# A change to a kernel

A Trainium2 kernel in raw Bass. Each change is traced through the code before it is run; then its result is given, and at the end why.

## The inputs

From the reference program:

~~~python
kernel_name = 'mk_adaln_ffn_d2_seqx_r8_ce3ab3'
~~~

The reference program's inputs, by name, type and shape:

~~~text
x: float32 [4, 256, 256]
fside_BxSx1_0: float32 [4, 256, 1]
cond_2048: float32 [4, 256]
L0_ffn_w_gate: float32 [1024, 256]
L0_ffn_w_up: float32 [1024, 256]
L0_ffn_w_down: float32 [256, 1024]
L1_cond_W_ih: float32 [256, 768]
L1_cond_W_hh: float32 [256, 768]
L1_cond_b_ih: float32 [768]
L1_cond_b_hh: float32 [768]
L1_ffn_w_gate: float32 [1024, 256]
L1_ffn_w_up: float32 [1024, 256]
L1_ffn_w_down: float32 [256, 1024]
L1_ffn_ln_weight: float32 [1024]
~~~

## The kernel

This version passes the check below. Parts that the changes do not touch are left out, as marked.

~~~python
from contextlib import ExitStack
import concourse.bass as bass
from concourse import mybir
F32 = mybir.dt.float32
F16 = mybir.dt.float16
BF16 = mybir.dt.bfloat16
FP8 = mybir.dt.float8e4
I32 = mybir.dt.int32
I16 = mybir.dt.int16
ALU = mybir.AluOpType
ACT = mybir.ActivationFunctionType
AX = mybir.AxisListType
ABSMAX = bass.bass_isa.ReduceOp.absmax
RADD = bass.bass_isa.ReduceOp.add
P = 128
# ... lines 16 to 19 left out
STEPS = 32
# ... lines 21 to 37 left out
):
    B, T, H = x.shape
    I = w0_gate.shape[0]
    G = w_ih.shape[1]
    NJ = T // P
    KC = H // P
    IC = I // P
    ROW = NJ * H
    NBLK = T // STEPS
# ... lines 47 to 49 left out
    with ExitStack() as ctx:
        def sb(name, shape, dt):
            return ctx.enter_context(nc.sbuf_tensor(name, shape, dt))
        def psum(name, cols):
            return ctx.enter_context(nc.psum_tensor(name, [P, cols], F32))
        def sem(name):
            return ctx.enter_context(nc.semaphore(name))
# ... lines 57 to 61 left out
        w1 = [sb(f"w1_{n}", [P, 2 * I], F32) for n in "gud"]
        wih = sb("wih", [P, KC, G], F32)
# ... lines 64 to 66 left out
        identb = sb("identb", [P, P], BF16)
# ... lines 68 to 72 left out
        nhalf = sb("nhalf", [P, 16], F32)
# ... lines 74 to 82 left out
        khi = sb("khi", [P, B, ROW], I16)
        klo = sb("klo", [P, B, ROW], I16)
# ... lines 85 to 91 stand in the diff
        eq = sb("eq", [P, B, ROW], BF16)
        rank = klo[:, :, :].bitcast(F16).rearrange("p b (j f) -> p b j f", j=NJ)
        need = sb("need", [P, B], F32)
        left = sb("left", [P, NJ, B], F32)
# ... lines 96 to 101 left out
        wm = w1
        wq = [sb(f"wq{n}", [P, 2 * I], BF16) for n in range(3)]
# ... lines 104 to 110 stand in the diff
        me = sb("me", [P, NMX], F32)
        mr = sb("mr", [P, NMX], F32)
        y8 = sb("y8", [P, I], FP8)
        yc = sb("yc", [P, I], BF16)
# ... lines 115 to 120 left out
        x1T = bigE[:, :].rearrange("p (c k n) -> p c k n", c=KC, k=NBLK)
# ... lines 122 to 126 left out
        whs = whh
        whi = sb("whi", [P, KC, G], F16)
        wlo = sb("wlo", [P, KC, G], F16)
        idS = sb("idS", [P, P], BF16)
        bias = sb("bias", [P, 6], F32)
        bhn = sb("bhn", [P, 3, KC], BF16)
        bhr = sb("bhr", [P, 2, KC], F32)
# ... lines 134 to 141 stand in the diff
        nrow = sb("nrow", [P, GC, 4], F32)
        rrow = sb("rrow", [P, GC, 3], F32)
        npre = sb("npre", [P, GC, 3], F32)
        wabs = cond_bc[:, :, :].rearrange("p b f -> p (b f)").bitcast(BF16)
        wsum = sb("wsum", [P, 3], F32)
        wtot = sb("wtot", [P, 3], F32)
        wmean = sb("wmean", [P, 3], F32)
# ... lines 149 to 162 left out
        hqT = sb("hqT", [P, KC, P], BF16)
# ... lines 164 to 172 left out
        x1k = sb("x1k", [P, H], F32)
# ... lines 174 to 177 left out
        negz = sb("negz", [P, 4], F32)
        psA = psum("psA", 1024)
        psB = psum("psB", 1024)
        pk = [psum(f"pk{n}", 512) for n in range(4)]
# ... lines 182 to 184 left out
        w1_in = [sem(f"w1_in{n}") for n in range(3)]
        wih_in, whh_in, lnw_in = sem("wih_in"), sem("whh_in"), sem("lnw_in")
        const0, const_ok = sem("const0"), sem("const_ok")
        cols_ps, cols_ok = sem("cols_ps"), sem("cols_ok")
# ... lines 189 to 195 stand in the diff
            sem(n) for n in ("rank_ok", "pref_ps", "need_ok", "left_ok", "tie_ok", "sel_ok"))
        mxp_ok, we_ok, wrnd_ok, wr_ok, wq_ok = (
            sem(n) for n in ("mxp_ok", "we_ok", "wrnd_ok", "wr_ok", "wq_ok"))
        w0t_ps, w0t_ok = sem("w0t_ps"), sem("w0t_ok")
        selT_ps, selT_ok, selblk_ok, g0_ps, u0_ps, sig0_ok, gs0_ok, inter_ok = (
            sem(n) for n in ("selT_ps", "selT_ok", "selblk_ok", "g0_ps", "u0_ps", "sig0_ok", "gs0_ok", "inter_ok"))
        ma_ok, me_ok, mr_ok, y8_ok, yc_ok, ms_ok, iq_ok = (
            sem(n) for n in ("ma_ok", "me_ok", "mr_ok", "y8_ok", "yc_ok", "ms_ok", "iq_ok"))
        iqT_ps, iqT_ok, x1_ps, x1_ok = (sem(n) for n in ("iqT_ps", "iqT_ok", "x1_ps", "x1_ok"))
        gmax_ok, gmax2_ok, gred_ok, gexp_ok, gsc_ok, gs_ok, gsi_ok = (
            sem(n) for n in ("gmax_ok", "gmax2_ok", "gred_ok", "gexp_ok", "gsc_ok", "gs_ok", "gsi_ok"))
        whs_ok, whi_ok, wlo_ok, idS_ok, bias_ok, ginit, h0s_ok = (
            sem(n) for n in ("whs_ok", "whi_ok", "wlo_ok", "idS_ok", "bias_ok", "ginit", "h0s_ok"))
        gi_ps, gx_ok, gihi_ok, gy_ok, gimid_ok, gi_ok = (
# ... lines 210 to 212 left out
        wsum_ok, wtot_ok, wmean_ok, wsc_ok, w1m_ok, w1q_ok, w1t_ps, w1t_ok = (
            sem(n) for n in ("wsum_ok", "wtot_ok", "wmean_ok", "wsc_ok", "w1m_ok", "w1q_ok", "w1t_ps", "w1t_ok"))
# ... lines 215 to 218 left out
        coef_ok, vdiv_ok, vrec_ok, vscale_ok, vrnd_ok, vq_ok, vqT_ps, vqT_ok, x1k_ps, x1k_ok, y_ps, res_ok = (
            sem(n) for n in ("coef_ok", "vdiv_ok", "vrec_ok", "vscale_ok", "vrnd_ok", "vq_ok", "vqT_ps", "vqT_ok", "x1k_ps", "x1k_ok", "y_ps", "res_ok"))
        out_ok = sem("out_ok")
        kl_ok, bhn_ok, x1blk_ok, va_ok, cout_ok, cm_ok, hblk_ok, mrs_ok, ms16_ok = (
            sem(n) for n in ("kl_ok", "bhn_ok", "x1blk_ok", "va_ok", "cout_ok", "cm_ok", "hblk_ok", "mrs_ok", "ms16_ok"))
        ghalf0, grow_ok = sem("ghalf0"), sem("grow_ok")
        def wait(eng, s, n):
            if not (isinstance(n, int) and n == 0):
                eng.wait_ge(s, n)
# ... lines 228 to 236 left out
        def wchunk_src(w, n, c, i):
            if n < 2:
                k, o = i // 2, i % 2
                at = (2 * c + o) * H + k * P
            else:
                at = c * 512 + i * P
            return w[:, at:at + P]
        def wchunk_dst(wT, n, c):
            if n < 2:
                return wT[:, :, 2 * c * P:2 * (c + 1) * P]
            return wT[:, 4 * (c % 2):4 * (c % 2) + 4, (c // 2) * P:(c // 2 + 1) * P]
        w0T = [w0gT, w0uT, w0dT]
        w1T = [w1gT, w1uT, w1dT]
# ... lines 250 to 259 stand in the diff
            else:
                v = g[:, par, :, 2 * GC + 1:4 * GC:2]
# ... lines 262 to 297 left out
        def _(pool):
# ... lines 299 to 322 left out
            for n in range(3):
                pool.wait_ge(we_ok, n + 1)
                nc.gpsimd.tensor_tensor(wn[n][:, :], wn[n][:, :], wm[n][:, :], ALU.add).then_inc(wrnd_ok, 1)
                pool.wait_ge(wrnd_ok, n + 1)
                nc.gpsimd.tensor_tensor(wn[n][:, :], wn[n][:, :], wm[n][:, :], ALU.subtract).then_inc(wr_ok, 1)
# ... lines 328 to 338 stand in the diff
                                              bhn[:, k, c:c + 1].unsqueeze(2).broadcast_to([P, STEPS, B])).then_inc(ginit, 1)
            def copy_mask(tile):
                wait(pool, u0_ps, tile * 2)
                nc.gpsimd.tensor_copy(selblk[:, :, :], selT[:, :, bass.ds(tile, 1), :].rearrange("p c k n -> p c (k n)")
                                      ).then_inc(selblk_ok, 1)
# ... lines 344 to 353 left out
            def ffn0_dequant(tile, half):
                sl, bl = slice(512 * half, 512 * half + 512), slice(16 * half, 16 * half + 16)
                pool.wait_ge(ms16_ok, tile + 1)
                pool.wait_ge(yc_ok, tile * 2 + (half + 1))
                if not half:
                    wait(pool, iqT_ps, tile)
                nc.gpsimd.tensor_tensor(blocks(iq[:, sl]), blocks(yc[:, sl]), over_blocks(ms16[:, bl]),
                                        ALU.mult).then_inc(iq_ok, 1)
            def ln_weight(blk, half):
# ... lines 363 to 369 stand in the diff
                    wait(pool, hT_ps, done)
                    pool.wait_ge(h32_ok, blk * STEPS)
                    nc.gpsimd.tensor_copy(x1blk[:, :, :], x1T[:, :, bass.ds(done, 1), :].rearrange("p c k n -> p c (k n)")
# ... lines 373 to 380 stand in the diff
                    nc.gpsimd.tensor_tensor(c_u[:, :], c_inv[:, :], wmean[:, 1:2], ALU.mult).then_inc(fcoef_ok, 1)
                    pool.wait_ge(fcoef_ok, done * 8 + 2)
                    nc.gpsimd.tensor_tensor(c_gu[:, :], c_g[:, :], c_u[:, :], ALU.mult).then_inc(fcoef_ok, 1)
                    pool.wait_ge(fcoef_ok, done * 8 + 3)
# ... lines 385 to 395 stand in the diff
                pool.wait_ge(ssq_ok, done * 2 + 2)
                nc.gpsimd.tensor_tensor(c_ss[:, :], ssq[:, 0:1], ssq[:, 1:2], ALU.add).then_inc(fcoef_ok, 1)
                pool.wait_ge(fcoef_ok, done * 8 + 5)
# ... lines 399 to 407 left out
                pool.wait_ge(coef_ok, done + 1)
                pool.wait_ge(vamax_ok, done + 1)
                nc.gpsimd.tensor_tensor(c_va[:, :], c_norm[:, :], c_vamax[:, :], ALU.mult).then_inc(va_ok, 1)
                pool.wait_ge(vrec_ok, done + 1)
# ... lines 412 to 424 stand in the diff
                pool_block(i * 2 + 2, 1, True, True)
            pool_block(NBLK - 1, 0, False, True)
            pool_block(NBLK, 1, False, True)
        @block.scalar
        def _(act):
# ... lines 430 to 432 left out
            nc.scalar.copy(cols[:, :], pk[3][:, 0:28]).then_inc(cols_ok, 1)
            for b in range(B):
                act.wait_ge(nrmax_ok, b + 1)
# ... lines 436 to 441 stand in the diff
            for s in range(2):
                with act.Fori(0, 16) as i:
# ... lines 444 to 463 stand in the diff
                    nc.scalar.copy(selT[:, c, 4 * j:4 * j + 4, :].rearrange("p k (b u) -> p b k u", b=B),
                                   pk[j][:, 256 * c:256 * c + 256].bitcast(BF16).rearrange("p (b k u) -> p b k u", b=B, k=4)
                                   ).then_inc(selT_ok, 1)
# ... lines 467 to 470 left out
            def act_gi(u, nblk):
# ... lines 472 to 490 stand in the diff
                if u == 3:
# ... lines 492 to 522 stand in the diff
                if u in W1_STEP:
                    c = W1_STEP.index(u)
                    act.wait_ge(wsc_ok, 1)
                    wait(act, w1q_ok, c)
# ... lines 527 to 536 left out
            def act_block(blk, ffn0, ffn1):
                for u in range(STEPS):
# ... lines 539 to 542 left out
                    if ffn1:
                        act_ffn(u, blk - 1)
                    else:
                        act_w1(u)
# ... lines 547 to 557 stand in the diff
                act_block(i * 2 + 2, True, True)
            act_block(NBLK - 1, False, True)
# ... lines 560 to 562 left out
        def _(pe):
# ... lines 564 to 566 left out
            def count(n, g, masks, waits):
                for b in (2 * g, 2 * g + 1):
                    pe.wait_ge(masks, waits + (b % 2 + 1))
                    for c in range(4):
                        mm = nc.tensor.matmul(psA_bank[g][:, b % 2:b % 2 + 1], masks_of[masks][:, b, c * P:(c + 1) * P],
# ... lines 572 to 580 left out
            for j in range(NJ):
                for c in range(KC):
                    for b in range(B):
                        mm = nc.tensor.transpose(pk[2 * j + c][:, b * P:(b + 1) * P], xs[:, b, j, c * P:(c + 1) * P], ident[:, :])
            mm.then_inc(xT_ps, 1)
            pe.wait_ge(const_ok, 43)
            for s in range(2):
# ... lines 588 to 611 stand in the diff
                    for c in range(KC):
# ... lines 613 to 654 stand in the diff
            def pe_ffn(u, blk):
                if u == 1:
                    pe.wait_ge(hblk_ok, blk + 1)
                    for c in range(KC):
# ... lines 659 to 694 stand in the diff
                    mm.then_inc(x1k_ps, 1)
            def pe_w1(u):
                if u - 2 in W1_STEP:
                    c = W1_STEP.index(u - 2)
                    pe.wait_ge(w1q_ok, c + 1)
                    for i in range(4):
                        src = wchunk_src(w1q[:, c % 2, :], c // 4, 0, i)
                        mm = nc.tensor.transpose(psA_bank[c % 2][:, 64 * i:64 * i + 64].bitcast(BF16), src, identb[:, :])
# ... lines 703 to 740 left out
            def pe_preload(t, par, u):
# ... lines 742 to 746 left out
                preload_n(par, u)
            def pe_block(blk, par, ffn0, ffn1):
                for u in range(STEPS):
# ... lines 750 to 756 stand in the diff
                    else:
                        pe_w1(u)
                    if u < STEPS - 1:
# ... lines 760 to 773 stand in the diff
            preload_r(0, 0)
# ... lines 775 to 784 left out
        def _(dve):
            v = nc.vector
            for b in range(B):
# ... lines 788 to 794 stand in the diff
                for j in range(NJ):
                    v.tensor_scalar(st[:, b, j, :], cond_bc[:, b, :], cols[:, NJ * b + j:NJ * b + j + 1], H ** -0.5,
# ... lines 797 to 835 left out
                v.tensor_scalar(wm[n][:, :], wm[n][:, :], 0.25, 1.5 * 2.0 ** 22, ALU.max, ALU.mult).then_inc(we_ok, 1)
# ... lines 837 to 879 stand in the diff
            for b in range(B):
                v.tensor_scalar(kdist[:, b, :], khi[:, b, :], thr[0][:, b:b + 1], 65536.0, ALU.subtract, ALU.mult).then_inc(kd_ok, 1)
# ... lines 882 to 949 left out
            dve.wait_ge(h0s_ok, 1)
# ... lines 951 to 993 stand in the diff
            def dve_gi(u, mid, nblk, par):
                k, gate = {(g, a): (a, GI_DVE[g]) for g in GI_DVE for a in range(4)}.get((u, int(not mid)), (None, None))
                if k is None:
                    k, gate = {(g + 1, a): (a + 2, GI_DVE[g]) for g in GI_DVE for a in range(2)}.get((u, int(not mid)), (None, None))
# ... lines 998 to 1004 stand in the diff
                elif k == 1:
                    dve.wait_ge(gihi_ok, n + 1)
                    v.tensor_tensor(yv, xv, g3[0], ALU.subtract).then_inc(gy_ok, 1)
# ... lines 1008 to 1025 left out
            def dve_ffn(u, mid, blk):
                at = 2 * u + (not mid)
                if at == 3:
                    dve.wait_ge(hT_ps, blk + 1)
                    v.tensor_reduce(c_amax[:, :], psB_bank[0][:, 0:H], AX.X, ALU.max, apply_absolute_value=True).then_inc(ha_ok, 1)
                if at == 4:
                    dve.wait_ge(ha_ok, blk + 1)
                    v.tensor_scalar(c_inv[:, :], c_amax[:, :], 1e-5, 1.0 / 127.0, ALU.max, ALU.mult).then_inc(hdiv_ok, 1)
# ... lines 1034 to 1072 stand in the diff
                    dve.wait_ge(x1k_ok, blk + 1)
                    v.scalar_tensor_tensor(res[:, :], psB_bank[1][:, 0:H], c_out[:, :], x1k[:, :], ALU.mult, ALU.add).then_inc(res_ok, 1)
            def dve_slot(u, mid, blk, par, ffn0, ffn1):
# ... lines 1076 to 1082 left out
            def dve_block(blk, par, ffn0, ffn1):
                for u in range(STEPS):
# ... lines 1085 to 1098 left out
                    v.tensor_tensor(part[:, 1, :, 3], hnew[:, 3::4], part[:, 0, :, 3], ALU.subtract).then_inc(hlo_ok, 1)
                    v.tensor_copy(nrow[:, :, 1], hnew[:, 2::4]).then_inc(hprev_ok, 1)
                    dve_slot(u, False, blk, par, ffn0, ffn1)
# ... lines 1102 to 1107 stand in the diff
            dve.wait_ge(lnw_in, 16)
            dve_block(0, 0, True, False)
            with dve.Fori(0, NBLK // 2 - 1) as i:
# ... lines 1111 to 1137 left out
~~~

## The check

Each version is built for the chip and then run in the instruction-level simulator with its race detector on. The run must end, and the outputs must be finite and agree with the reference within bounds. A version can fail by a data race, a semaphore race, a deadlock, NaN or inf, wrong values, a read of memory that it has not written, or a refusal by the build. The simulator fills memory that was never written with NaN and refuses most reads of bytes that still belong to an earlier tile. The race detector takes semaphore waits and drains, with what follows from them, as order. Queue order serves between TensorE's matmuls and transposes, except in the row-tile case below; on another engine it does not order a compute instruction's write after an earlier compute instruction's read, whatever the distance. It also counts as data races, when nothing orders them, two engines on one PSUM bank and 32-partition quadrant, reads included; two matmuls from different row tiles of one tiling mode into one bank and quadrant; and two Pool instructions in which different Q7 cores both read or both write the same 16 partitions, the cores being counted from each operand's start partition. A wait on an engine's compute instruction covers its earlier compute instructions. Most reads of SBUF or PSUM bytes last written under another tensor's name are refused, padding included.

## Change 1, to the kernel above

~~~diff
--- before.py
+++ after.py
@@ -85,7 +85,7 @@
         klamp = khi
         hit = sb("hit", [P, B, ROW], BF16)
         cnt_sb = sb("cnt_sb", [P, B], F16)
-        cand = [sb(f"cand{s}", [P, B], F32) for s in range(2)]
+        low = [sb(f"low{s}", [P, B], F32) for s in range(2)]
         sg = [sb(f"sg{s}", [P, B], F32) for s in range(2)]
         thr = [sb(f"thr{s}", [P, B], F32) for s in range(2)]
         gt = sb("gt", [P, B, ROW], BF16)
@@ -104,7 +104,7 @@
         w0gT = sb("w0gT", [P, KC, I], BF16)
         w0uT = sb("w0uT", [P, KC, I], BF16)
         w0dT = sb("w0dT", [P, IC, H], BF16)
-        selT = sb("selT", [P, KC, NBLK, P], BF16)
+        selT = sb("selT", [P, KC, NBLK + 1, P], BF16)
         selblk = sb("selblk", [P, KC, P], BF16)
         inter = bigA[:, 0:I]
         ma = sb("ma", [P, NMX], F32)
@@ -134,8 +134,8 @@
         h0s = sb("h0s", [P, GC], F32)
         gi = [w0[k // 2][:, I * (k % 2):I * (k % 2 + 1)].bitcast(BF16).rearrange("p (a u g) -> p a u g", a=2, u=STEPS)
               for k in range(3)]
-        gx = sb("gx", [P, KC, P], F32)
-        gy = sb("gy", [P, KC, P], F32)
+        gx = sb("gx", [P, 3, KC, P], F32)
+        gy = sb("gy", [P, 3, KC, P], F32)
         hist = bigS[:, :].rearrange("p (a u g) -> p a u g", a=2, u=STEPS)
         hpart = sb("hpart", [P, 2, 2, GC, 4], F16)
         zrow = sb("zrow", [P, GC, 4], F32)
@@ -189,7 +189,7 @@
         nrmax_ok, exp_ok, st_ok, rinv_ok, adj_ok = (sem(n) for n in ("nrmax_ok", "exp_ok", "st_ok", "rinv_ok", "adj_ok"))
         flip_ok, key_ok, khi_ok, klo_ok = (sem(n) for n in ("flip_ok", "key_ok", "khi_ok", "klo_ok"))
         hit_ok, part_ps, part_sb, total_ps = (sem(n) for n in ("hit_ok", "part_ps", "part_sb", "total_ps"))
-        cand_ok, sg_ok, thr_ok = (sem(n) for n in ("cand_ok", "sg_ok", "thr_ok"))
+        low_ok0, low_ok, sg_ok, thr_ok = (sem(n) for n in ("low_ok0", "low_ok", "sg_ok", "thr_ok"))
         xT_ps, xT_ok = sem("xT_ps"), sem("xT_ok")
         kd_ok, kd2_ok, gt_ok, eq_ok = (sem(n) for n in ("kd_ok", "kd2_ok", "gt_ok", "eq_ok"))
         rank_ok, pref_ps, need_ok, left_ok, tie_ok, sel_ok = (
@@ -250,10 +250,11 @@
         psA_bank = [psA[:, 0:512], psA[:, 512:1024]]
         psB_bank = [psB[:, 0:512], psB[:, 512:1024]]
         ps_r, ps_z, ps_n, ps_gi = pk
-        GI_PE = {19: 0, 20: 1, 25: 2, 26: 3, 27: 4, 28: 5}
-        GI_ACT = {21: 0, 26: 1, 28: 2}
-        GI_DVE = {22: 0, 27: 1, 29: 2}
-        W1_STEP = [7, 8, 9, 10, 11, 12, 13, 16, 19, 22, 23, 24]
+        GI_PE = {24: (0, 1), 25: (2,), 26: (3,), 27: (4,), 28: (5,)}
+        GI_ACT = {24: 0, 26: 1, 28: 2}
+        GI_DVE = {25: 0, 27: 1, 29: 2}
+        gi_bank = [ps_gi, psA_bank[0], ps_gi]
+        W1_STEP = [7, 8, 9, 10, 11, 12, 13, 14, 21, 27, 28, 29]
         def gi_pair(g, par, gate):
             if gate < 2:
                 v = g[:, par, :, gate * GC:(gate + 1) * GC]
@@ -328,11 +329,16 @@
                 pool.wait_ge(wr_ok, n + 1)
                 nc.gpsimd.tensor_tensor(blocks(wq[n][:, :]), blocks(wn[n][:, :]), over_blocks(mxs[:, n, :]),
                                         ALU.mult).then_inc(wq_ok, 1)
+            pool.wait_ge(wsum_ok, 3)
+            nc.gpsimd.partition_all_reduce(wtot[:, :], wsum[:, :], P, RADD).then_inc(wtot_ok, 1)
+            pool.wait_ge(wtot_ok, 1)
+            nc.gpsimd.tensor_scalar(wmean[:, :], wtot[:, :], 1.0 / (I * H), 1e-5, ALU.mult, ALU.max).then_inc(wmean_ok, 1)
+            nc.gpsimd.memset(selT[:, :, NBLK, :], 0.0).then_inc(wmean_ok, 1)
             pool.wait_ge(gmax2_ok, 1)
             nc.gpsimd.partition_all_reduce(gred[:, :], gmax[:, :], P, ABSMAX).then_inc(gred_ok, 1)
-            pool.wait_ge(bhn_ok, 3)
-            for k in range(3):
-                for par in range(2):
+            def n_bias(par):
+                pool.wait_ge(bhn_ok, 3)
+                for k in range(3):
                     for c in range(KC):
                         at = 2 * GC + 2 * B * c
                         nc.gpsimd.tensor_copy(gi[k][:, par, :, at:at + 2 * B:2],
@@ -363,7 +369,7 @@
                 sl = slice(512 * half, 512 * half + 512)
                 pool.wait_ge(hu_ok, blk * 4 + 2 * (half + 1))
                 nc.gpsimd.tensor_tensor(hv[:, sl], hg[:, sl], lnw[:, sl], ALU.mult).then_inc(hv_ok, 1)
-            def pool_block(blk, par, ffn0, ffn1):
+            def pool_block(blk, par, ffn0, ffn1, more=True):
                 tile, done = blk + 1, blk - 1
                 if ffn1:
                     wait(pool, x1k_ps, done)
@@ -373,8 +379,6 @@
                                           ).then_inc(x1blk_ok, 1)
                     nc.gpsimd.tensor_copy(hblk[:, :, :, :].rearrange("p c b u -> p (c b) u"),
                                           hist[:, par, :, :].rearrange("p u (g e) -> p g u e", e=4)[:, :, :, 2]).then_inc(hblk_ok, 1)
-                if ffn0:
-                    copy_mask(tile)
                 if ffn1:
                     pool.wait_ge(hdiv_ok, done + 1)
                     nc.gpsimd.tensor_tensor(c_g[:, :], c_inv[:, :], wmean[:, 0:1], ALU.mult).then_inc(fcoef_ok, 1)
@@ -385,11 +389,13 @@
                     nc.gpsimd.tensor_tensor(c_gu2[:, :], c_gu[:, :], c_gu[:, :], ALU.mult).then_inc(fcoef_ok, 1)
                 if ffn0:
                     ffn0_scale(tile)
-                    ffn0_dequant(tile, 0)
                 if ffn1:
                     ln_weight(done, 0)
                 if ffn0:
+                    ffn0_dequant(tile, 0)
                     ffn0_dequant(tile, 1)
+                    if more:
+                        copy_mask(tile + 1)
                 if not ffn1:
                     return
                 ln_weight(done, 1)
@@ -412,13 +418,11 @@
                 nc.gpsimd.tensor_tensor(c_vrnd[:, :], c_norm[:, :], c_vs[:, :], ALU.mult).then_inc(vscale_ok, 1)
                 nc.gpsimd.tensor_tensor(c_out[:, :], c_vinv[:, :], wmean[:, 2:3], ALU.mult).then_inc(cout_ok, 1)
             pool.wait_ge(selT_ok, 2)
+            copy_mask(0)
+            n_bias(0)
+            pool.wait_ge(selT_ok, 4)
             pool_block(-1, 1, True, False)
-            pool.wait_ge(wsum_ok, 3)
-            nc.gpsimd.partition_all_reduce(wtot[:, :], wsum[:, :], P, RADD).then_inc(wtot_ok, 1)
-            pool.wait_ge(wtot_ok, 1)
-            nc.gpsimd.tensor_scalar(wmean[:, :], wtot[:, :], 1.0 / (I * H), 1e-5, ALU.mult, ALU.max).then_inc(wmean_ok, 1)
-            pool.wait_ge(wmean_ok, 1)
-            pool.wait_ge(selT_ok, 4)
+            n_bias(1)
             pool_block(0, 1, True, False)
             with pool.Fori(0, NBLK // 2 - 1) as i:
                 pool_block(i * 2 + 1, 0, True, True)
@@ -436,6 +440,12 @@
                 for j in range(NJ):
                     nc.scalar.activation(expx[:, b, j, :], xs[:, b, j, :], ACT.Exp, bias=nrmax[:, b, j:j + 1],
                                          accum_out=rsum[:, b, j:j + 1]).then_inc(exp_ok, 1)
+            act.wait_ge(xT_ps, 1)
+            act.wait_ge(klo_ok, B)
+            for j in range(NJ):
+                for c in range(KC):
+                    nc.scalar.copy(x1T[:, c, 4 * j:4 * j + 4, :].rearrange("p k (b u) -> p b k u", b=B),
+                                   pk[2 * j + c][:, :].rearrange("p (b k u) -> p b k u", b=B, k=4)).then_inc(xT_ok, 1)
             def part_copy(n, g):
                 act.wait_ge(part_ps, n + 1)
                 nc.scalar.copy(cnt_sb[:, 2 * g:2 * g + 2], psA_bank[g][:, 0:2]).then_inc(part_sb, 1)
@@ -444,20 +454,17 @@
                     for g in range(2):
                         part_copy(i * 2 + (32 * s + g), g)
                 if not s:
-                    for j in range(NJ):
-                        for c in range(KC):
-                            act.wait_ge(xT_ps, 1)
-                            nc.scalar.copy(x1T[:, c, 4 * j:4 * j + 4, :].rearrange("p k (b u) -> p b k u", b=B),
-                                           pk[2 * j + c][:, :].rearrange("p (b k u) -> p b k u", b=B, k=4)).then_inc(xT_ok, 1)
-            for n in range(3):
-                for c in range(4):
-                    act.wait_ge(w0t_ps, 4 * n + c + 1)
-                    nc.scalar.copy(wchunk_dst(w0T[n], n, c), pk[(4 * n + c) % 2][:, 0:256].bitcast(BF16)
-                                   .rearrange("p (a b) -> p a b", a=(2 if n < 2 else 4))).then_inc(w0t_ok, 1)
+                    for n in range(3):
+                        for c in range(4):
+                            act.wait_ge(w0t_ps, 4 * n + c + 1)
+                            nc.scalar.copy(wchunk_dst(w0T[n], n, c), pk[(4 * n + c) % 4][:, 0:256].bitcast(BF16)
+                                           .rearrange("p (a b) -> p a b", a=(2 if n < 2 else 4))).then_inc(w0t_ok, 1)
             for g in range(2):
                 part_copy(64 + g, g)
-            act.wait_ge(whs_ok, 1)
-            nc.scalar.copy(whi[:, :, :], whs[:, :, :]).then_inc(whi_ok, 1)
+            for n in range(3):
+                act.wait_ge(w1_in[n], 16)
+                wait(act, wsum_ok, n)
+                nc.scalar.activation(wabs[:, :], w1[n][:, :], ACT.Abs, accum_out=wsum[:, n:n + 1]).then_inc(wsum_ok, 1)
             for j in range(NJ):
                 act.wait_ge(selT_ps, j + 1)
                 for c in range(KC):
@@ -472,19 +479,20 @@
                 if u in GI_ACT:
                     gate = GI_ACT[u]
                     act.wait_ge(gi_ps, nblk * 6 + (2 * gate + 2))
-                    wait(act, gi_ok, nblk * 3 + gate)
+                    if not (isinstance(nblk, int) and nblk == 0):
+                        act.wait_ge(gi_ok, nblk * 3 + (gate - 2))
                     for c in range(KC):
                         m = KC * gate + c
-                        nc.scalar.activation(gx[:, c, :], ps_gi[:, P * c:P * (c + 1)], ACT.Identity,
+                        nc.scalar.activation(gx[:, gate, c, :], gi_bank[gate][:, P * c:P * (c + 1)], ACT.Identity,
                                              bias=bias[:, m:m + 1]).then_inc(gx_ok, 1)
             def act_ffn0(u, tile):
-                if u in (2, 5):
-                    half = int(u == 5)
+                if u in (2, 6):
+                    half = int(u == 6)
                     act.wait_ge(g0_ps, tile * 2 + (half + 1))
                     if half:
                         act.wait_ge(gs0_ok, tile * 4 + 2)
                     nc.scalar.activation(sig0[:, :], psA_bank[0], ACT.Sigmoid).then_inc(sig0_ok, 1)
-                if u == 15:
+                if u == 18:
                     act.wait_ge(iqT_ps, tile + 1)
                     nc.scalar.copy(flat(iqT[:, :, :]), psB_bank[0].bitcast(BF16)).then_inc(iqT_ok, 1)
             def act_ffn(u, blk):
@@ -492,31 +500,31 @@
                     act.wait_ge(hrec_ok, blk + 1)
                     nc.scalar.activation(ha[:, :], psB_bank[0][:, 0:H], ACT.Identity, bias=magic[:, :],
                                          scale=c_s[:, :]).then_inc(hrnd_ok, 1)
-                if u == 7:
+                if u == 5:
                     act.wait_ge(hqT_ps, blk + 1)
                     nc.scalar.copy(flat(hqT[:, :, :]), psB_bank[0][:, 0:P].bitcast(BF16)).then_inc(hqT_ok, 1)
-                if u in (8, 11):
-                    half = int(u == 11)
+                if u in (10, 14):
+                    half = int(u == 14)
                     act.wait_ge(g1_ps, blk * 2 + (half + 1))
                     act.wait_ge(fcoef_ok, blk * 8 + 1)
                     if half:
                         act.wait_ge(hg_ok, blk * 4 + 2)
                     nc.scalar.activation(sig[:, :], psA_bank[0], ACT.Sigmoid, scale=c_g[:, :]).then_inc(sig_ok, 1)
-                if u in (12, 14):
-                    half = int(u == 14)
+                if u in (13, 17):
+                    half = int(u == 17)
                     act.wait_ge(hu_ok, blk * 4 + 2 * (half + 1))
                     wait(act, ssq_ok, blk * 2 + half)
                     nc.scalar.activation(sq[:, :], hg[:, 512 * half:512 * half + 512], ACT.Square,
                                          accum_out=ssq[:, half:half + 1]).then_inc(ssq_ok, 1)
-                if u in (19, 20):
-                    half = int(u == 20)
+                if u in (20, 21):
+                    half = int(u == 21)
                     act.wait_ge(vscale_ok, blk + 1)
                     nc.scalar.activation(vt[:, 512 * half:512 * half + 512], hv[:, 512 * half:512 * half + 512],
                                          ACT.Identity, bias=magic[:, :], scale=c_vrnd[:, :]).then_inc(vrnd_ok, 1)
-                if u == 22:
+                if u == 23:
                     act.wait_ge(vqT_ps, blk + 1)
                     nc.scalar.copy(flat(vqT[:, :, :]), psB_bank[0].bitcast(BF16)).then_inc(vqT_ok, 1)
-                if u == 29:
+                if u == 1:
                     act.wait_ge(x1k_ps, blk + 1)
                     nc.scalar.copy(x1k[:, :], psA_bank[1][:, 0:H]).then_inc(x1k_ok, 1)
             def act_w1(u):
@@ -547,11 +555,9 @@
             for u in range(STEPS):
                 act_ffn0(u, 0)
                 act_gi(u, 0)
-                if u in (3, 4, 6):
-                    n = (3, 4, 6).index(u)
-                    act.wait_ge(w1_in[n], 16)
-                    wait(act, wsum_ok, n)
-                    nc.scalar.activation(wabs[:, :], w1[n][:, :], ACT.Abs, accum_out=wsum[:, n:n + 1]).then_inc(wsum_ok, 1)
+                if u == 6:
+                    act.wait_ge(whs_ok, 1)
+                    nc.scalar.copy(whi[:, :, :], whs[:, :, :]).then_inc(whi_ok, 1)
             act_block(0, True, False)
             with act.Fori(0, NBLK // 2 - 1) as i:
                 act_block(i * 2 + 1, True, True)
@@ -588,24 +594,28 @@
                 with pe.Fori(0, 16) as i:
                     for g in range(2):
                         count(i * 2 + (32 * s + g), g, hit_ok, i * 4 + (64 * s + 2 * g))
-            pe.wait_ge(xT_ok, 4)
-            for n in range(3):
-                pe.wait_ge(wq_ok, n + 1)
-                for c in range(4):
-                    if 4 * n + c >= 2:
-                        pe.wait_ge(w0t_ok, 4 * n + c - 1)
-                    for i in range(4):
-                        mm = nc.tensor.transpose(pk[(4 * n + c) % 2][:, 64 * i:64 * i + 64].bitcast(BF16),
-                                                 wchunk_src(wq[n], n, c, i), identb[:, :])
-                    mm.then_inc(w0t_ps, 1)
+                if s:
+                    continue
+                pe.wait_ge(xT_ok, 4)
+                for n in range(3):
+                    pe.wait_ge(wq_ok, n + 1)
+                    for c in range(4):
+                        if 4 * n + c >= 4:
+                            pe.wait_ge(w0t_ok, 4 * n + c - 3)
+                        for i in range(4):
+                            mm = nc.tensor.transpose(pk[(4 * n + c) % 4][:, 64 * i:64 * i + 64].bitcast(BF16),
+                                                     wchunk_src(wq[n], n, c, i), identb[:, :])
+                        mm.then_inc(w0t_ps, 1)
             for g in range(2):
                 count(64 + g, g, gt_ok, 2 * g)
+            pe.wait_ge(w0t_ok, 12)
             pe.wait_ge(rank_ok, 8)
             last = [rank[:, :, j, H - 1] for j in range(NJ)]
             nc.tensor.matmul(pk[2][:, 0:B], lowerh[:, :], last[0], start=True, stop=True)
             nc.tensor.matmul(pk[2][:, B:2 * B], onesh[:, :], last[0], start=True, stop=False)
             nc.tensor.matmul(pk[2][:, B:2 * B], lowerh[:, :], last[1], start=False, stop=True).then_inc(pref_ps, 1)
-            pe.wait_ge(w0t_ok, 12)
+            F0_PE = dict(zip((0, 2, 3, 4, 5, 6, 7, 8), [(h, up, c) for h in range(2) for up in range(2) for c in range(KC)]))
+            F1_PE = dict(zip(range(9, 17), [(h, up, c) for h in range(2) for up in range(2) for c in range(KC)]))
             for j in range(NJ):
                 for b in range(B):
                     pe.wait_ge(sel_ok, b + 1)
@@ -613,42 +623,50 @@
                         mm = nc.tensor.transpose(pk[j][:, 64 * (B * c + b):64 * (B * c + b + 1)].bitcast(BF16),
                                                  sel[:, b, j * H + c * P:j * H + (c + 1) * P], identb[:, :])
                 mm.then_inc(selT_ps, 1)
-            def pe_ffn0(u, tile):
-                if u in (2, 3, 5, 6):
-                    half = int(u >= 5)
-                    up = u in (3, 6)
+            def pe_ffn0(u, tile, ffn1):
+                if u in F0_PE:
+                    half, up, c = F0_PE[u]
                     ps, wT, done = (psA_bank[1], w0uT, u0_ps) if up else (psA_bank[0], w0gT, g0_ps)
-                    if half:
-                        pe.wait_ge(inter_ok if up else gs0_ok, tile * 4 + 2)
-                    else:
-                        pe.wait_ge(selblk_ok, tile + 1)
-                    for c in range(KC):
-                        mm = nc.tensor.matmul(ps, selblk[:, c, :], wT[:, c, 512 * half:512 * half + 512],
-                                              start=(c == 0), stop=(c == KC - 1))
-                    mm.then_inc(done, 1)
-                if u == 15:
-                    pe.wait_ge(iq_ok, tile * 2 + 2)
-                    for c in range(IC):
+                    if c == 0:
+                        if half:
+                            pe.wait_ge(inter_ok if up else gs0_ok, tile * 4 + 2)
+                        elif up:
+                            if ffn1:
+                                pe.wait_ge(x1k_ok, tile - 1)
+                        else:
+                            pe.wait_ge(selblk_ok, tile + 1)
+                    mm = nc.tensor.matmul(ps, selblk[:, c, :], wT[:, c, 512 * half:512 * half + 512],
+                                          start=(c == 0), stop=(c == KC - 1))
+                    if c == KC - 1:
+                        mm.then_inc(done, 1)
+                if u in (17, 18):
+                    half = u - 17
+                    if not half:
+                        pe.wait_ge(iq_ok, tile * 2 + 2)
+                    for c in range(4 * half, 4 * half + 4):
                         mm = nc.tensor.transpose(psB_bank[0][:, 64 * c:64 * c + 64].bitcast(BF16), iq[:, c * P:(c + 1) * P],
                                                  identb[:, :])
-                    mm.then_inc(iqT_ps, 1)
-                if u in (16, 17):
-                    hc = u - 16
-                    pe.wait_ge(iqT_ok, tile + 1)
-                    for c in range(IC):
+                    if half:
+                        mm.then_inc(iqT_ps, 1)
+                if u in (19, 20, 21, 22):
+                    hc, half = (u - 19) // 2, (u - 19) % 2
+                    if u == 19:
+                        pe.wait_ge(iqT_ok, tile + 1)
+                    for c in range(4 * half, 4 * half + 4):
                         mm = nc.tensor.matmul(psB_bank[1][:, hc * P:(hc + 1) * P], w0dT[:, c, hc * P:(hc + 1) * P], iqT[:, c, :],
                                               start=(c == 0), stop=(c == IC - 1))
-                    mm.then_inc(x1_ps, 1)
+                    if half:
+                        mm.then_inc(x1_ps, 1)
             def pe_gi(u, nblk):
-                if u in GI_PE:
-                    m = GI_PE[u]
+                for m in GI_PE.get(u, ()):
+                    gate = m // KC
                     if m == 0:
                         pe.wait_ge(x1_ok, nblk + 1)
-                    if m % KC == 0:
-                        wait(pe, gx_ok, nblk * 6 + m)
+                    if m % KC == 0 and gate != 1:
+                        wait(pe, gx_ok, nblk * 6 + m if not gate else nblk * 6 + 2)
                     at = P * (m % KC)
                     for c in range(KC):
-                        mm = nc.tensor.matmul(ps_gi[:, at:at + P], wih[:, c, m * P:(m + 1) * P],
+                        mm = nc.tensor.matmul(gi_bank[gate][:, at:at + P], wih[:, c, m * P:(m + 1) * P],
                                               x1T[:, c, bass.ds(nblk, 1), :].rearrange("p k n -> p (k n)"),
                                               start=(c == 0), stop=(c == KC - 1))
                     mm.then_inc(gi_ps, 1)
@@ -659,36 +677,35 @@
                         mm = nc.tensor.transpose(psB_bank[0][:, c * P:(c + 1) * P],
                                                  hblk[:, c, :, :].rearrange("p b u -> p (b u)"), ident[:, :])
                     mm.then_inc(hT_ps, 1)
-                if u == 7:
+                if u == 5:
                     pe.wait_ge(hq_ok, blk + 1)
                     for c in range(KC):
                         mm = nc.tensor.transpose(psB_bank[0][:, 64 * c:64 * c + 64].bitcast(BF16), hq[:, c * P:(c + 1) * P], identb[:, :])
                     mm.then_inc(hqT_ps, 1)
-                if u in (8, 9, 11, 12):
-                    half = int(u >= 11)
-                    up = u in (9, 12)
+                if u in F1_PE:
+                    half, up, c = F1_PE[u]
                     ps, wT, done = (psA_bank[1], w1uT, u1_ps) if up else (psA_bank[0], w1gT, g1_ps)
-                    if half:
+                    if c == 0 and half:
                         pe.wait_ge(hu_ok if up else hg_ok, blk * 4 + 2)
-                    else:
+                    elif c == 0 and not up:
                         pe.wait_ge(w1t_ok, 12)
                         pe.wait_ge(hqT_ok, blk + 1)
-                    for c in range(KC):
-                        mm = nc.tensor.matmul(ps, hqT[:, c, :], wT[:, c, 512 * half:512 * half + 512], start=(c == 0), stop=(c == KC - 1))
-                    mm.then_inc(done, 1)
-                if u == 22:
+                    mm = nc.tensor.matmul(ps, hqT[:, c, :], wT[:, c, 512 * half:512 * half + 512], start=(c == 0), stop=(c == KC - 1))
+                    if c == KC - 1:
+                        mm.then_inc(done, 1)
+                if u == 23:
                     pe.wait_ge(vq_ok, blk * 2 + 2)
                     for c in range(IC):
                         mm = nc.tensor.transpose(psB_bank[0][:, 64 * c:64 * c + 64].bitcast(BF16), vq[:, c * P:(c + 1) * P], identb[:, :])
                     mm.then_inc(vqT_ps, 1)
-                if u in (23, 24):
-                    half = int(u == 24)
-                    pe.wait_ge(vqT_ok, blk + 1)
-                    for c in range(4 * half, 4 * half + 4):
+                if u in (29, 30, 31):
+                    if u == 29:
+                        pe.wait_ge(vqT_ok, blk + 1)
+                    for c in {29: range(0, 4), 30: range(4, 6), 31: range(6, 8)}[u]:
                         mm = nc.tensor.matmul(psB_bank[1][:, 0:H], vqT[:, c, :], w1dT[:, c, :], start=(c == 0), stop=(c == IC - 1))
-                    if half:
+                    if u == 31:
                         mm.then_inc(y_ps, 1)
-                if u == 29:
+                if u == 1:
                     pe.wait_ge(x1blk_ok, blk + 1)
                     for c in range(KC):
                         mm = nc.tensor.transpose(psA_bank[1][:, c * P:(c + 1) * P], x1blk[:, c, :], ident[:, :])
@@ -750,7 +767,7 @@
                     t = blk * STEPS + u
                     pe_step(t, u)
                     if ffn0:
-                        pe_ffn0(u, blk + 1)
+                        pe_ffn0(u, blk + 1, ffn1)
                         pe_gi(u, blk + 1)
                     if ffn1:
                         pe_ffn(u, blk - 1)
@@ -760,14 +777,16 @@
                         pe_preload(t, par, u + 1)
                     elif ffn0:
                         pe.wait_ge(gi_ok, blk * 3 + 6)
+                        if not ffn1:
+                            pe.wait_ge(ginit, 12)
                         pe_preload(t, 1 - par, 0)
             pe.wait_ge(need_ok, 2)
             pe.wait_ge(wih_in, 16)
             for u in range(STEPS):
-                pe_ffn0(u, 0)
+                pe_ffn0(u, 0, False)
                 pe_gi(u, 0)
             pe.wait_ge(gi_ok, 3)
-            pe.wait_ge(ginit, 12)
+            pe.wait_ge(ginit, 6)
             pe.wait_ge(grow_ok, 7)
             pe.wait_ge(idS_ok, 1)
             pe.wait_ge(wlo_ok, 1)
@@ -788,7 +807,8 @@
                 dve.wait_ge(x_in[b], 16)
                 v.tensor_reduce(nrmax[:, b, :], xs[:, b, :, :], AX.X, ALU.max, negate=True).then_inc(nrmax_ok, 1)
             for s in range(2):
-                v.memset(cand[s][:, :], 0.0).then_inc(cand_ok, 1)
+                v.memset(low[s][:, :], 0.0).then_inc(low_ok0, 1)
+                v.memset(sg[s][:, :], 0.0).then_inc(low_ok0, 1)
             dve.wait_ge(cond_in, 16)
             dve.wait_ge(cols_ok, 1)
             for b in range(B):
@@ -837,43 +857,43 @@
             def search(s, keys):
                 def compare(p, b):
                     if b % 2 == 0:
-                        dve.wait_ge(cand_ok, p * 2 + (32 * s + 1 + b // 2) if keys_late(p) else 2 + 32 * s)
-                    v.tensor_scalar(hit[:, b, :], keys[:, b, :], cand[s][:, b:b + 1], None, ALU.is_ge).then_inc(hit_ok, 1)
-                def keys_late(p):
-                    return not (isinstance(p, int) and p == 0)
+                        dve.wait_ge(sg_ok, p * 2 + (32 * s + 1 + b // 2))
+                    v.tensor_scalar(hit[:, b, :], keys[:, b, :], low[s][:, b:b + 1], sg[s][:, b:b + 1],
+                                    ALU.subtract, ALU.is_ge).then_inc(hit_ok, 1)
+                def lower(p, g):
+                    two = slice(2 * g, 2 * g + 2)
+                    dve.wait_ge(hit_ok, p * 4 + (64 * s + 2 * g + 2))
+                    v.scalar_tensor_tensor(low[s][:, two], low[s][:, two], nhalf[:, bass.ds(p, 1)], sg[s][:, two],
+                                           ALU.add, ALU.add).then_inc(low_ok, 1)
                 def decide(p, g):
                     two = slice(2 * g, 2 * g + 2)
+                    wait(dve, low_ok, p * 2 + (32 * s + g + 1))
                     dve.wait_ge(total_ps, p * 2 + (32 * s + g + 1))
                     v.tensor_scalar(sg[s][:, two], psB_bank[g][:, 0:2], float(TOPK), stepv[:, bass.ds(p, 1)],
                                     ALU.is_ge, ALU.mult).then_inc(sg_ok, 1)
-                def move(p, g):
-                    two = slice(2 * g, 2 * g + 2)
-                    dve.wait_ge(hit_ok, p * 4 + (64 * s + 2 * g + 2))
-                    dve.wait_ge(sg_ok, p * 2 + (32 * s + g + 1))
-                    v.scalar_tensor_tensor(cand[s][:, two], cand[s][:, two], nhalf[:, bass.ds(p, 1)], sg[s][:, two],
-                                           ALU.add, ALU.add).then_inc(cand_ok, 1)
                 for b in range(B):
                     compare(0, b)
+                lower(0, 0)
                 decide(0, 0)
-                move(0, 0)
                 with dve.Fori(0, 5) as i:
                     for k in range(3):
-                        p = i * 3 + (k + 1)
-                        before = i * 3 + k
+                        p, before = i * 3 + (k + 1), i * 3 + k
                         compare(p, 0)
+                        compare(p, 1)
+                        lower(before, 1)
                         decide(before, 1)
-                        compare(p, 1)
-                        move(before, 1)
+                        lower(p, 0)
                         compare(p, 2)
                         compare(p, 3)
                         decide(p, 0)
-                        move(p, 0)
+                lower(15, 1)
                 decide(15, 1)
-                move(15, 1)
-                dve.wait_ge(cand_ok, 32 * s + 34)
-                v.tensor_scalar(thr[s][:, :], cand[s][:, :], -0.5, None, ALU.add).then_inc(thr_ok, 1)
-            dve.wait_ge(cand_ok, 2)
+                dve.wait_ge(sg_ok, 32 * s + 34)
+                v.scalar_tensor_tensor(thr[s][:, :], low[s][:, :], -0.5, sg[s][:, :], ALU.add, ALU.add).then_inc(thr_ok, 1)
+            dve.wait_ge(low_ok0, 4)
             dve.wait_ge(khi_ok, 4)
+            for n in range(2):
+                v.memset(negz[:, n:n + 1], 0.0).then_inc(sg_ok, 1)
             search(0, khi)
             dve.wait_ge(thr_ok, 1)
             dve.wait_ge(klo_ok, 4)
@@ -951,43 +971,41 @@
             v.tensor_copy(hpart[:, 0, 0, :, 3], h0s[:, :]).then_inc(hhi_ok, 1)
             dve.wait_ge(hhi_ok, 1)
             v.tensor_tensor(hpart[:, 0, 1, :, 3], h0s[:, :], hpart[:, 0, 0, :, 3], ALU.subtract).then_inc(hlo_ok, 1)
-            dve.wait_ge(whi_ok, 1)
-            v.tensor_tensor(wlo[:, :, :], whs[:, :, :], whi[:, :, :], ALU.subtract).then_inc(wlo_ok, 1)
             def dve_ffn0(u, mid, tile):
                 at = 2 * u + (not mid)
-                if at in (6, 7, 12, 13):
-                    q = (6, 7, 12, 13).index(at)
+                if at in (6, 7, 14, 15):
+                    q = (6, 7, 14, 15).index(at)
                     sl = slice(256 * (q % 2), 256 * (q % 2) + 256)
                     dve.wait_ge(sig0_ok, tile * 2 + (q // 2 + 1))
                     v.tensor_tensor(inter[:, 256 * q:256 * q + 256], sig0[:, sl], psA_bank[0][:, sl], ALU.mult).then_inc(gs0_ok, 1)
-                if at in (8, 9, 14, 15):
-                    q = (8, 9, 14, 15).index(at)
+                if at in (9, 10, 17, 18):
+                    q = (9, 10, 17, 18).index(at)
                     sl, sq4 = slice(256 * (q % 2), 256 * (q % 2) + 256), slice(256 * q, 256 * q + 256)
                     dve.wait_ge(gs0_ok, tile * 4 + (q + 1))
                     dve.wait_ge(u0_ps, tile * 2 + (q // 2 + 1))
                     v.tensor_tensor(inter[:, sq4], inter[:, sq4], psA_bank[1][:, sl], ALU.mult).then_inc(inter_ok, 1)
-                if at in (10, 11, 16, 17):
-                    q = (10, 11, 16, 17).index(at)
+                if at in (11, 12, 19, 20):
+                    q = (11, 12, 19, 20).index(at)
                     dve.wait_ge(inter_ok, tile * 4 + (q + 1))
                     v.tensor_reduce(ma[:, 8 * q:8 * q + 8], blocks(inter[:, 256 * q:256 * q + 256]), AX.X, ALU.max,
                                     apply_absolute_value=True).then_inc(ma_ok, 1)
-                if at == 17:
+                if at == 21:
                     dve.wait_ge(ma_ok, tile * 4 + 4)
                     v.tensor_scalar(me[:, :].bitcast(I32), ma[:, :].bitcast(I32), EXP_BITS, None, ALU.bitwise_and).then_inc(me_ok, 1)
-                if at == 18:
+                if at == 22:
                     dve.wait_ge(me_ok, tile + 1)
                     wait(dve, ms16_ok, tile)
                     v.tensor_scalar(ms[:, :], me[:, :], 2.0 ** -125, None, ALU.max).then_inc(ms_ok, 1)
-                if at == 19:
+                if at == 23:
                     dve.wait_ge(ms_ok, tile + 1)
                     v.reciprocal(mr[:, :], ms[:, :]).then_inc(mr_ok, 1)
-                if at in (23, 25):
-                    half = int(at == 25)
+                if at in (27, 28):
+                    half = int(at == 28)
                     sl = slice(512 * half, 512 * half + 512)
                     known(dve)
                     dve.wait_ge(y8_ok, tile * 2 + (half + 1))
                     v.tensor_scalar(yc[:, sl], y8[:, sl], 7.5 / 64, -7.5 / 64, ALU.min, ALU.max).then_inc(yc_ok, 1)
-                if at == 35:
+                if at == 45:
                     xt = x1T[:, :, bass.ds(tile, 1), :].rearrange("p c k n -> p c (k n)")
                     dve.wait_ge(x1_ps, tile * 2 + 2)
                     v.tensor_tensor(xt, psB_bank[1][:, 0:H].rearrange("p (c n) -> p c n", c=KC), xt, ALU.add).then_inc(x1_ok, 1)
@@ -998,7 +1016,7 @@
                 if k is None:
                     return
                 g3, n = [gi_pair(g, par, gate) for g in gi], nblk * 3 + gate
-                xv, yv = (t[:, :, :].rearrange("p c (b u) -> p (c b) u", b=B) for t in (gx, gy))
+                xv, yv = (t[:, gate, :, :].rearrange("p c (b u) -> p (c b) u", b=B) for t in (gx, gy))
                 if k == 0:
                     dve.wait_ge(gx_ok, n * 2 + 2)
                     v.tensor_copy(g3[0], xv).then_inc(gihi_ok, 1)
@@ -1034,39 +1052,39 @@
                 if at == 5:
                     dve.wait_ge(hdiv_ok, blk + 1)
                     v.reciprocal(c_s[:, :], c_inv[:, :]).then_inc(hrec_ok, 1)
-                if at == 9:
+                if at == 8:
                     dve.wait_ge(hrnd_ok, blk + 1)
                     v.tensor_scalar(hq[:, :], ha[:, :], -MAGIC, 127.0, ALU.add, ALU.min).then_inc(hq_ok, 1)
-                if at in (18, 19, 24, 25):
-                    q = (18, 19, 24, 25).index(at)
+                if at in (22, 23, 30, 31):
+                    q = (22, 23, 30, 31).index(at)
                     sl = slice(256 * (q % 2), 256 * (q % 2) + 256)
                     dve.wait_ge(sig_ok, blk * 2 + (q // 2 + 1))
                     v.tensor_tensor(hg[:, 256 * q:256 * q + 256], sig[:, sl], psA_bank[0][:, sl], ALU.mult).then_inc(hg_ok, 1)
-                if at in (20, 21, 26, 27):
-                    q = (20, 21, 26, 27).index(at)
+                if at in (25, 26, 33, 34):
+                    q = (25, 26, 33, 34).index(at)
                     sl, sq4 = slice(256 * (q % 2), 256 * (q % 2) + 256), slice(256 * q, 256 * q + 256)
                     dve.wait_ge(hg_ok, blk * 4 + (q + 1))
                     dve.wait_ge(u1_ps, blk * 2 + (q // 2 + 1))
                     v.tensor_tensor(hg[:, sq4], hg[:, sq4], psA_bank[1][:, sl], ALU.mult).then_inc(hu_ok, 1)
-                if at in (30, 31, 33, 34):
-                    q = (30, 31, 33, 34).index(at)
+                if at in (29, 32, 36, 37):
+                    q = (29, 32, 36, 37).index(at)
                     dve.wait_ge(hv_ok, blk * 2 + (q // 2 + 1))
                     v.tensor_reduce(vmax[:, q:q + 1], hv[:, 256 * q:256 * q + 256], AX.X, ALU.max,
                                     apply_absolute_value=True).then_inc(vmax_ok, 1)
-                if at == 34:
+                if at == 37:
                     dve.wait_ge(vmax_ok, blk * 4 + 4)
                     v.tensor_reduce(c_vamax[:, :], vmax[:, :], AX.X, ALU.max).then_inc(vamax_ok, 1)
-                if at == 36:
+                if at == 39:
                     dve.wait_ge(va_ok, blk + 1)
                     v.tensor_scalar(c_vinv[:, :], c_va[:, :], 1e-5, 1.0 / 127.0, ALU.max, ALU.mult).then_inc(vdiv_ok, 1)
                     dve.wait_ge(vdiv_ok, blk + 1)
                     v.reciprocal(c_vs[:, :], c_vinv[:, :]).then_inc(vrec_ok, 1)
-                if at in (40, 42):
-                    half = int(at == 42)
+                if at in (42, 44):
+                    half = int(at == 44)
                     dve.wait_ge(vrnd_ok, blk * 2 + (half + 1))
                     v.tensor_scalar(vq[:, 512 * half:512 * half + 512], vt[:, 512 * half:512 * half + 512], -MAGIC, 127.0,
                                     ALU.add, ALU.min).then_inc(vq_ok, 1)
-                if at == 62:
+                if at == 63:
                     dve.wait_ge(y_ps, blk + 1)
                     dve.wait_ge(cout_ok, blk + 1)
                     wait(dve, out_ok, blk * (16 * B))
@@ -1102,6 +1120,9 @@
             for u in range(STEPS):
                 for mid in (True, False):
                     dve_slot(u, mid, -1, 1, True, False)
+                if u == 12:
+                    dve.wait_ge(whi_ok, 1)
+                    v.tensor_tensor(wlo[:, :, :], whs[:, :, :], whi[:, :, :], ALU.subtract).then_inc(wlo_ok, 1)
             dve.wait_ge(wmean_ok, 1)
             v.reciprocal(wsc[:, :], wmean[:, :]).then_inc(wsc_ok, 1)
             dve.wait_ge(grow_ok, 7)
~~~

### Trace

1. The hunks, in order.
- `cand` becomes `low`; `selT` gains a ninth slot; `gx` and `gy` get a gate dimension.
- `cand_ok` becomes `low_ok0` and `low_ok`.
- The `GI_*` and `W1_STEP` tables move; `gi_bank` puts gate 1 in `psA_bank[0]`.
- Pool: `wmean` moves earlier, a memset of the `selT` slot is added, `n_bias(par)` is split, and `copy_mask` runs one tile ahead.
- ACT: the `xT` copies, `w0t` copies, `wabs` and `whi` are moved, and the FFN steps are renumbered. The `x1k` copy goes from u 29 to u 1.
- PE: `w0t` uses four banks, FFN matmuls are split over steps, `x1k` transposes go from u 29 to u 1, and y moves to 29..31.
- DVE: the search is rewritten, slots are renumbered, `res` goes from slot 62 to 63, and `wlo` moves into the warm-up.

2. Search arithmetic. The old candidate was `cand + nhalf + sg`. `lower` now stores `low + nhalf + sg_old`, and `decide` writes the new `sg`, so `low + sg` is the old `cand`. The compare is `keys - low >= sg`, with two fp32 pointer scalars, which the Vector engine allows. `thr` is `low - 0.5 + sg`, the same value.

3. Search counts. The two `negz` memsets bring `sg_ok` to 2.
- For s=0, `compare(0,0)` waits 1 and `compare(0,2)` waits 2. `decide(0,0)` makes 3, and `compare(1,0)` waits 2+1=3.
- At p=15, `decide(15,1)` gives 34, the waited value. For s=1 the first waits are 33 and 34, and the end is 66=32+34.
- `low_ok` order is (0,0),(0,1),(1,0)..., so the index 2p+g+1 matches.
- Is `low` overwritten under a compare? `lower` waits `hit_ok` at 4p+2g+2, which closes it. `decide` waits `low_ok` before replacing `sg`.
- Are hits overwritten under PE? `sg_ok` follows `total_ps`, hence PE's count.

4. Early transposes. ACT waits `klo_ok` 4 before writing `x1T` over `bigE`. DVE's own `klo_ok` wait stands directly after search 0, and the left-out producers come earlier on their queues. In the `w0t` loop, chunk 4 waits `w0t_ok` 1 and chunk 11 waits 8, matching four banks. `pk[2]` is taken for `pref` only after `w0t_ok` 12.

5. Pool start. `wsum_ok` 3 now comes after ACT's `part_copy(64+g)`, so Pool stalls until the counts finish. Whether a left-out DVE line wants `gred_ok` before `gt` is not printed. `wmean_ok` receives two increments, both from Pool in order, so DVE's wait at 1 covers the mean. Pool's later reads of `wmean` follow `hdiv_ok`, which DVE gives after its own `wmean_ok` wait.

6. Masks. `copy_mask(0)` follows `selT_ok` 2, which covers tiles 0..3. Block -1 copies tile 1 after `u0_ps` 2. Block 6 has tile 7 and copies slot 8, which the memset wrote as `selT`. PE waits `selblk_ok` tile+1. `ginit` reaches 6 for parity 0 and 12 for parity 1. PE waits 6 before the first preload and 12 at the end of block 0. These close.

7. Input-gate banks. Gates 0 and 2 share `ps_gi`; m=4 waits `gx_ok` 6n+2, so gate 0 has been read. Gate 1 in `psA_bank[0]` has no direct wait, but the FFN readers finished before `iq_ok` or `vq_ok`, on which PE has waited. The next `g0` matmul follows the wait on `gi_ok`. In block 0, `pe_w1` chunk 8 lands in `psA_bank[0]` at u 23 and m=2 follows at u 25. DVE's copy of that chunk is in left-out lines, so this stays open.

8. FFN banks. `x1` in `psB_bank[1]` is read at slot 45 (u 22), and PE waits `x1_ok` at u 24, before y at 29. `up` half 0 at u 3 waits `x1k_ok` tile-1, the count this block's copy reaches. Both close.

9. `x1k` against `res`. `res` reads `x1k` at slot 63, that is u 31 with mid False. ACT writes the next `x1k` at u 1 of the following block. Does that write follow the read? In a middle block, PE at u 1 runs its step first. That step needs the hidden-state parts DVE made in step 0, after slot 63 of the previous block. A wait on those covers `res`, and `x1k_ps` carries the order to ACT. It closes where steps run.

10. The last trip. T = NBLK*STEPS, so the steps end with block 7. The closing pass for block index 8 (`pool_block(NBLK, 1, False, True)`) does FFN work only; its PE and ACT lines are left out, but the same step functions serve it. In block 7, slot 63 runs `res` for FFN block 6. In the closing pass, ACT at u 1 has `act.wait_ge(x1k_ps, blk + 1)`, i.e. 8, then writes `x1k`. PE's eighth increment follows `hblk_ok` 8 and `x1blk_ok` 8.

11. What do those cover? Pool's copies wait `x1k_ps` 7, `hT_ps` 7 and `h32_ok` 256. The last `h32_ok` belongs to recurrence step 255. In `dve_block` the call `dve_slot(u, False, ...)` is the final line, after `hlo_ok` and `hprev_ok`. So the step's increments precede `res` on DVE, and waiting on them does not cover it. PE's y increment precedes `res` too. Nothing printed before ACT's u 1 waits on `res_ok` or on a later DVE instruction: `hT` feeds DVE slot 3, but ACT uses that result only at u 3. Formerly the copy was at u 29, after ACT had waited on `hrec_ok`, which DVE gives after `res`. The move to u 1 removed that cover for the closing pass.

12. Other checks. `whi` at warm-up u 6 and `wlo` after u 12 precede PE's `wlo_ok` wait. `gx` and `gy` grow by 2048 bytes each and `selT` by 512; the total cannot be formed.

13. Weighing. Search, masks and gate banks hold by count. The closing pass leaves DVE's read of `x1k` and ACT's overwrite unordered, on every schedule for a detector that goes by waits. The chunk-8 bank is a possible second fault of the same kind. The left-out closing lines could hold a further wait. A data race on `x1k` is the forecast.

Verdict before the run: it fails with a data race (chance of passing: 27 in 100).

### Result

The version failed with a data race.

~~~text
RaceCondition: Single-core race (core 0)
WRITE(x1k) without proper synchronization with prior op READ(x1k) which is DVE instruction #2098, but this WRITE is only synchronized with DVE instructions through #2095.
Prior Instruction I-11054 : DVE TensorScalarPtr wait:S[x1k_ok]>=7 out=[dt.float32@res_set:[[256, 128], [1, 256]]] in=[dt.float32@psB_set+512:[[1024, 128], [1, 256]], dt.float32@c_out_set:[[1, 128], [1, 1]], dt.float32@x1k_set:[[256, 128], [1, 256]]] op0=AluOpType.mult reverse0=False op1=AluOpType.add reverse1=False apply_transpose=False is_tensor_scalar_addr=False is_scalar_tensor_tensor=True is_tensor_tensor_scan=False negate_second_output=False  update:S[res_ok]++1
Current Instruction I-1835 : ACT TensorCopy wait:S[x1k_ps]>=8 out=[dt.float32@x1k_set:[[256, 128], [1, 256]]] in=[dt.float32@psA_set+512:[[1024, 128], [1, 256]]]  update:S[x1k_ok]++1
~~~

## Trying a fix

Trace step 11 found this fault. DVE #2098 is `res` for FFN block 6, which reads `x1k` after `x1k_ok` 7; ACT's overwrite holds only `x1k_ps` 8, and that reaches DVE #2095. A repair can make the copy wait for `res_ok` at `blk`, whatever step precedes it.

~~~diff
--- before.py
+++ after.py
@@ -526,4 +526,5 @@
                     nc.scalar.copy(flat(vqT[:, :, :]), psB_bank[0].bitcast(BF16)).then_inc(vqT_ok, 1)
                 if u == 1:
+                    wait(act, res_ok, blk)
                     act.wait_ge(x1k_ps, blk + 1)
                     nc.scalar.copy(x1k[:, :], psA_bank[1][:, 0:H]).then_inc(x1k_ok, 1)
~~~

`res_ok` rises once per FFN block, so 7 before the eighth copy covers the read by DVE #2098. The awaited `res` stands at slot 63 of the preceding block and needs only earlier copies, so no cycle of waits is visible. The first trip waits for 0. No space is added. Later closing-pass reuse of `psB_bank[1]`, `c_out` and `vqT` follows waits on later DVE results. The left-out closing lines, and values not yet compared, remain the main risk. Chance of passing: 88 in 100.

The patched version passed the check.

The run confirms that the race is gone and that no other fault shows in the check; the patched version was not run on a chip. The patch cures the fault, since the awaited `res_ok` increment comes from the very read that must finish. It keeps the move to `u == 1`. The wait need not stand on ACT itself: a wait for the same `res_ok` count on PE, ahead of the transposes that give `x1k_ps`, would order the copy after the read as well (not run).

## Why change 1 failed

The deciding rule is the check's: only semaphore waits and drains, with what follows from them, order two engines. Before the change, ACT's `hrec_ok` wait stood ahead of the copy. The Trainium skill's architecture page says engines run in parallel and unsynchronised access to one memory is a real hazard, so a chip is exposed too: a late `res` would add the next block's `x1k` (not run).

The trace in hindsight. The forecast was right, and step 11 decided it. Step 7's open doubt about chunk 8 in `psA_bank[0]`, and the possible second fault in step 13, are settled for the check: the patched version keeps those lines and passes. Step 5's unprinted `gred_ok` question closes the same way. Steps 9 and 10 rested partly on left-out PE and ACT lines.

To carry over. When a buffer's overwrite moves early in a software-pipelined block and its last read moves to the final slot, test the drain pass separately: the cross-engine traffic that ordered the two in steady blocks may not exist there.
